# A change to a kernel

A Trainium2 kernel in raw Bass. Each change is traced through the code before it is run; then its result is given, and at the end why.

## The inputs

The reference program's inputs, by name, type and shape:

~~~text
x: float32 [2, 2048, 512]
cond_1024: float32 [2, 512]
L0_cond_W1: float32 [512, 512]
L0_cond_b1: float32 [512]
L0_cond_W2: float32 [512, 512]
L0_cond_b2: float32 [512]
L1_cond_W_z: float32 [512, 512]
L1_cond_U_z: float32 [512, 512]
L1_cond_C_z: float32 [512, 512]
L1_cond_b_z: float32 [512]
L1_cond_W_r: float32 [512, 512]
L1_cond_U_r: float32 [512, 512]
L1_cond_C_r: float32 [512, 512]
L1_cond_b_r: float32 [512]
L1_cond_W: float32 [512, 512]
L1_cond_U: float32 [512, 512]
L1_cond_C: float32 [512, 512]
L1_cond_b: float32 [512]
~~~

## The kernel

This version passes the check below.

~~~python
from contextlib import ExitStack
import concourse.bass as bass
from concourse import mybir
ALU = mybir.AluOpType
ACT = mybir.ActivationFunctionType
F32 = mybir.dt.float32
F16 = mybir.dt.float16
I32 = mybir.dt.int32
AX_X = mybir.AxisListType.X
RMAX = bass.bass_isa.ReduceOp.max
P = 128
R, Z, H = 0, 1, 2
H_SCALE = 2.0 ** 13
EXP_MASK = 0x7F800000
def gru_kernel(nc, x, cond, W1, b1, W2, b2, W_z, U_z, C_z, b_z, W_r, U_r, C_r, b_r, W, U, C, b, out):
    B, T, D = x.shape
    K = D // P
    S = K * B
    HC = K // 2
    HS = S // 2
    TB = P // B
    NB = T // TB
    G = 3
    GM = G * K
    PARTS = 2
    ADDENDS = (2 * PARTS + 1, 2 * PARTS + 1, PARTS + 1)
    STEP, RUN, WIDE = 3, 8, 32
    SLOT = WIDE + RUN
    PITCH = HS * STEP
    KEEP, NEW = 0, PARTS
    BODY = TB // GM
    TURN = TB - GM * BODY
    assert BODY > K and TURN >= 3
    with ExitStack() as ctx:
        def sb(name, shape, dt=F32):
            return ctx.enter_context(nc.sbuf_tensor(name, shape, dt))
        def psum(name):
            return ctx.enter_context(nc.psum_tensor(name, [P, 512], F32))
        ident = sb("ident", [P, P])
        w_in = sb("w_in", [P, GM, K, P])
        w_stage = sb("w_stage", [P, K, P])
        u_raw = sb("u_raw", [P, G, K, D])
        u_part = sb("u_part", [P, G, PARTS, K, D], F16)
        c_in = sb("c_in", [P, G, K, D])
        mlp_w = sb("mlp_w", [P, 2, K, D])
        mlp_wT = sb("mlp_wT", [P, 2, K, D])
        condT = sb("condT", [P, K, B])
        bias_in = sb("bias_in", [P, 5, K])
        mlp_pre = sb("mlp_pre", [P, 2, S])
        mlp_tanh = sb("mlp_tanh", [P, 2, S])
        mlp_sig = sb("mlp_sig", [P, 2, S])
        hidden = sb("hidden", [P, S])
        gate2 = sb("gate2", [P, S])
        v_raw = sb("v_raw", [P, G, S])
        v_bias = sb("v_bias", [P, GM, B])
        u_max = sb("u_max", [P, G])
        u_all = sb("u_all", [P, G])
        u_lim = sb("u_lim", [P, G])
        u_pow = sb("u_pow", [P, G])
        u_inv = sb("u_inv", [P, G])
        u_scale = sb("u_scale", [P, G])
        pre_scale = sb("pre_scale", [P, G])
        tanh_scale = sb("tanh_scale", [P, G])
        x_tok = sb("x_tok", [P, D])
        y_next = sb("y_next", [P, S, TB])
        y_cur = sb("y_cur", [P, S, TB])
        xp = sb("xp", [P, GM, 2 * TB, B])
        hist = sb("hist", [P, S, 2 * TB])
        oT = sb("oT", [P, S, TB])
        o_tok = sb("o_tok", [P, D])
        r_scan = sb("r_scan", [P, S, STEP])
        n_scan = sb("n_scan", [P, S, STEP])
        h_cur, z_mul = r_scan[:, :, STEP - 1], n_scan[:, :, STEP - 1]
        h_part = sb("h_part", [P, 2 * 2 * PARTS * PITCH + RUN], F16)
        rh_part = sb("rh_part", [P, 2 * PARTS * PITCH + RUN], F16)
        th_z = sb("th_z", [P, S])
        z_keep = sb("z_keep", [P, S])
        keep = sb("keep", [P, S])
        zn = sb("zn", [P, S])
        ps_z, ps_x, ps_o, ps_p = (psum(f"ps_{n}") for n in ("z", "x", "o", "p"))
        pair_r, pair_h = (ctx.enter_context(nc.psum_tensor(f"pair_{n}", [P, 2, 512], F32)) for n in "rh")
        ps_r, ps_h = ([pair[:, hf, :] for hf in range(2)] for pair in (pair_r, pair_h))
        SUM = 256
        def cols(bank, g, m0, m1):
            runs = bank[:, SLOT * m0:SLOT * m1].rearrange("p (m a c) -> p m a c", c=RUN, m=m1 - m0)
            return runs[:, :, SLOT // RUN - ADDENDS[g]:, STEP - 1:STEP * B:STEP]
        names = ("ld_misc ld_mlp ld_u ld_c ld_w ident_zero ident_ok "
                 "mlp_tr mlp_ev mlp1_mm mlp1_pre mlp1_th mlp1_sig mlp1_h mlp2_mm mlp2_pre mlp2_th mlp2_sig gate_ok "
                 "v_mm v_raw_ok v_ok umax_ok uall_ok upow scale_ok uhi u_ok w_ok "
                 "x_in x_tr y_ok y_copied proj0_mm proj0_ok wst_in proj_mm o_sum o_tr o_ev out_st "
                 "seed0 r_seeded h0_ready r0_mm r1_mm z_mm z_keep h_ok h0_mm h1_mm r0_sum r1_sum z_sum h0_sum h1_sum r0_th r1_th z_th h0_th h1_th "
                 "rhi0 rhi1 rh0 rh1 keep_ok nhi0 nhi1 hs0 hs1 zn_ok copied scan_zero rh_zero")
        s = {n: ctx.enter_context(nc.semaphore("s_" + n)) for n in names.split()}
        block = ctx.enter_context(nc.Block())
        chunked = lambda w: w.rearrange("(c p) n -> p c n", p=P)
        kb = lambda a: a.rearrange("p (k b) -> p k b", b=B)
        UG, WG, CG = (U_r, U_z, U), (W_r, W_z, W), (C_r, C_z, C)
        half = (slice(0, HS), slice(HS, S))
        by_half = lambda a: a.rearrange("p (h s) -> p h s", h=2)
        def part_of(parts, count, hf, part):
            at = (hf * count + part) * PITCH
            return parts[:, at:at + PITCH]
        def place(parts, count, hf, part, step=STEP - 1):
            return part_of(parts, count, hf, part).rearrange("p (s c) -> p s c", c=STEP)[:, :, step]
        def keep_place(low):
            both = h_part[:, 0:2 * 2 * PARTS * PITCH].rearrange("p (h a s c) -> p h a s c", h=2, a=2 * PARTS, c=STEP)
            return both[:, :, KEEP + low, :, STEP - 1]
        BYTES = 16 * B
        @block.sync
        def _(sp):
            xb = [x[bb].rearrange("(n t) d -> n t d", t=TB) for bb in range(B)]
            ob = [out[bb].rearrange("(n t) d -> n t d", t=TB) for bb in range(B)]
            def load_x(n):
                for bb in range(B):
                    sp.dma_start(x_tok[bb * TB:(bb + 1) * TB, :], xb[bb][n]).then_inc(s["x_in"], 16)
            def store_out(n):
                for bb in range(B):
                    sp.dma_start(ob[bb][n], o_tok[bb * TB:(bb + 1) * TB, :]).then_inc(s["out_st"], 16)
            for n, w in enumerate((W1, W2)):
                sp.dma_start(mlp_w[:, n], chunked(w)).then_inc(s["ld_mlp"], 16)
            for k in range(K):
                sp.dma_start(condT[:, k, :], cond[:, k * P:(k + 1) * P].rearrange("b p -> p b"),
                             allow_slow_non_contiguous=True).then_inc(s["ld_misc"], 16)
            for n, v in enumerate((b1, b2, b_r, b_z, b)):
                sp.dma_start(bias_in[:, n, :], v.rearrange("(c p) -> p c", p=P),
                             allow_slow_non_contiguous=True).then_inc(s["ld_misc"], 16)
            load_x(0)
            for n, w in enumerate(UG):
                sp.dma_start(u_raw[:, n], chunked(w)).then_inc(s["ld_u"], 16)
            for n, w in enumerate(WG):
                for m in range(K):
                    sp.dma_start(w_in[:, n * K + m], chunked(w)[:, :, m * P:(m + 1) * P]).then_inc(s["ld_w"], 16)
            for n, w in enumerate(CG):
                sp.dma_start(c_in[:, n], chunked(w)).then_inc(s["ld_c"], 16)
            sp.wait_ge(s["x_tr"], 1)
            load_x(1)
            sp.wait_ge(s["w_ok"], G)
            with sp.Fori(0, NB) as n:
                sp.wait_ge(s["x_tr"], sp.snap(n + 2))
                load_x(sp.snap((n + 2) % NB))
                sp.wait_ge(s["o_ev"], sp.snap(n + 1))
                store_out(sp.snap((n + (NB - 1)) % NB))
                with sp.Fori(0, GM) as i:
                    sp.wait_ge(s["proj_mm"], sp.snap(n * GM + i + 1))
                    sp.dma_start(w_stage[:, :, :], w_in[:, i]).then_inc(s["wst_in"], 16)
            sp.wait_ge(s["o_ev"], NB + 1)
            store_out(NB - 1)
            sp.wait_ge(s["x_in"], BYTES * (NB + 2))
            sp.wait_ge(s["out_st"], BYTES * (NB + 2))
        @block.gpsimd
        def _(pool):
            nc.gpsimd.memset(ident[:, :], 0.0).then_inc(s["ident_zero"], 1)
            pool.wait_ge(s["ident_zero"], 1)
            nc.gpsimd.affine_select(out=ident[:, :], in_=ident[:, :], compare_op=ALU.not_equal, fill=1.0,
                                    base=0, pattern=[[-1, P]], channel_multiplier=1).then_inc(s["ident_ok"], 1)
            nc.gpsimd.memset(r_scan[:, :, :], 0.0)
            nc.gpsimd.memset(n_scan[:, :, :], 0.0)
            nc.gpsimd.memset(rh_part[:, :], 0.0).then_inc(s["rh_zero"], 1)
            nc.gpsimd.memset(h_part[:, :], 0.0).then_inc(s["scan_zero"], 1)
            pool.wait_ge(s["rh_zero"], 1)
            for hf in range(2):
                for step in range(STEP - 1):
                    nc.gpsimd.memset(place(rh_part, PARTS, hf, 0, step), -1.0)
            nc.gpsimd.memset(hist[:, :, TB:2 * TB], 0.0)
            nc.gpsimd.memset(y_cur[:, :, :], 0.0)
            pool.wait_ge(s["scan_zero"], 1)
            for hf in range(2):
                nc.gpsimd.memset(place(h_part, 2 * PARTS, hf, NEW, 0), -1.0).then_inc(s[f"hs{hf}"], 1)
            nc.gpsimd.memset(xp[:, :, TB:2 * TB, :], 0.0).then_inc(s["h0_ready"], 1)
            pool.wait_ge(s["umax_ok"], G)
            nc.gpsimd.partition_all_reduce(u_all[:, :], u_max[:, :], P, RMAX).then_inc(s["uall_ok"], 1)
        @block.tensor
        def _(pe):
            pe.wait_ge(s["ident_ok"], 1)
            def transpose_block(bank, src):
                for c in range(K):
                    last = nc.tensor.transpose(bank[:, c * P:(c + 1) * P], src(c), ident[:, :])
                return last
            pe.wait_ge(s["ld_mlp"], 16 * 2)
            for n in range(2):
                for ki in range(K):
                    i = n * K + ki
                    if i >= 2:
                        pe.wait_ge(s["mlp_ev"], i - 1)
                    transpose_block((ps_x, ps_p)[i % 2],
                                    lambda c: mlp_w[:, n, c, ki * P:(ki + 1) * P]).then_inc(s["mlp_tr"], 1)
            pe.wait_ge(s["ld_misc"], 16 * (5 + K))
            pe.wait_ge(s["mlp_ev"], 2 * K)
            def small_product(bank, col, weight, rhs):
                for m in range(K):
                    for k in range(K):
                        last = nc.tensor.matmul(bank[:, col + m * B:col + (m + 1) * B], weight[:, k, m * P:(m + 1) * P],
                                                rhs[:, k, :], start=(k == 0), stop=(k == K - 1))
                return last
            small_product(ps_o, 0, mlp_wT[:, 0], condT).then_inc(s["mlp1_mm"], 1)
            pe.wait_ge(s["mlp1_h"], 1)
            small_product(ps_o, 0, mlp_wT[:, 1], kb(hidden[:, :])).then_inc(s["mlp2_mm"], 1)
            pe.wait_ge(s["x_in"], BYTES)
            transpose_block(ps_x, lambda c: x_tok[:, c * P:(c + 1) * P]).then_inc(s["x_tr"], 1)
            def projection(bank, col, weight, k):
                return nc.tensor.matmul(bank[:, col:col + P], weight[:, k, :],
                                        y_next[:, k * B:(k + 1) * B, :].rearrange("p b t -> p (b t)"),
                                        start=(k == 0), stop=(k == K - 1))
            pe.wait_ge(s["w_ok"], G)
            pe.wait_ge(s["y_ok"], 2)
            pe.wait_ge(s["gate_ok"], 1)
            for g, bank in enumerate((ps_x, ps_o, ps_p)):
                for m in range(K):
                    for k in range(K):
                        last = projection(bank, m * P, w_in[:, g * K + m], k)
                last.then_inc(s["proj0_mm"], 1)
            pe.wait_ge(s["ld_c"], 16 * G)
            for g in range(G):
                last = small_product(ps_z, g * S, c_in[:, g], condT)
            last.then_inc(s["v_mm"], 1)
            pe.wait_ge(s["u_ok"], G)
            pe.wait_ge(s["seed0"], G)
            pe.wait_ge(s["h0_ready"], 1)
            def tile_product(bank, m, g, gm, k, parts, first):
                n = ADDENDS[g] - 1
                at = k // HC * n * PITCH + k % HC * B * STEP
                runs = parts[:, at:at + n * PITCH].rearrange("p (a c) -> p a c", c=PITCH)[:, :, 0:RUN]
                moving = runs.unsqueeze(1).broadcast_to([P, WIDE // (n * RUN), n, RUN])
                for part in range(PARTS):
                    last = nc.tensor.matmul(bank[:, SLOT * m:SLOT * m + WIDE].rearrange("p (r a c) -> p r a c", a=n, c=RUN),
                                            u_part[:, g, part, k, gm * P:(gm + 1) * P], moving,
                                            start=first and part == 0, stop=False, skip_group_check=True)
                return last
            def staggered(banks, g, parts, src, name, t1):
                def product(mh, m, k):
                    return tile_product(banks[mh], m, g, mh * HC + m, k, parts, k == 0 and m == 0)
                first, second = ([(m, k) for m in range(HC) for k in range(kh * HC, (kh + 1) * HC)] for kh in range(2))
                ahead = 3 if g == R else 2
                pe.wait_ge(s[src + "0"], t1)
                for m, k in first:
                    product(0, m, k)
                for m, k in first[:ahead]:
                    product(1, m, k)
                pe.wait_ge(s[src + "1"], t1)
                for m, k in second:
                    last = product(0, m, k)
                last.then_inc(s[name + "0_mm"], 1)
                for m, k in first[ahead:] + second:
                    last = product(1, m, k)
                last.then_inc(s[name + "1_mm"], 1)
            def steps(t0, count, proj=None, turn=None):
                for u in range(count):
                    t1 = pe.snap(t0 + (u + 1))
                    pe.wait_ge(s["r_seeded"], t1)
                    staggered(ps_r, R, h_part, "hs", "r", t1)
                    for m in range(K):
                        for k in range(K):
                            last = tile_product(ps_z, m, Z, m, k, h_part, k == 0 and m == 0)
                    last.then_inc(s["z_mm"], 1)
                    staggered(ps_h, H, rh_part, "rh", "h", t1)
                    if proj is not None:
                        if u == 0:
                            pe.wait_ge(s["wst_in"], proj[0])
                            pe.wait_ge(s["y_ok"], proj[1])
                        if u < K:
                            last = projection(ps_p, 0, w_stage, u)
                        if u == K - 1:
                            last.then_inc(s["proj_mm"], 1)
                    if turn is not None and u == 0:
                        pe.wait_ge(s["x_in"], turn[0])
                        transpose_block(ps_x, lambda c: x_tok[:, c * P:(c + 1) * P]).then_inc(s["x_tr"], 1)
                    if turn is not None and u == 2:
                        put_out(turn[1])
            def put_out(nb):
                pe.wait_ge(s["o_sum"], nb * 2 if isinstance(nb, int) else pe.snap(nb * 2))
                transpose_block(ps_o, lambda c: oT[:, c * B:(c + 1) * B, :].rearrange("p b t -> p (b t)"))\
                    .then_inc(s["o_tr"], 1)
            with nc.Fori(0, NB, engines=[mybir.EngineType.PE], hint_back_edge=True) as n:
                nb = pe.snap(n + 1)
                steps(pe.snap(n * TB), TURN, turn=(pe.snap(n * BYTES + 2 * BYTES), nb))
                y_count = pe.snap(n * 2 + 4)
                with pe.Fori(0, GM) as i:
                    steps(pe.snap(n * TB + i * BODY + TURN), BODY, proj=(pe.snap((n * GM + i + 1) * 16), y_count))
            put_out(NB + 1)
        @block.scalar
        def _(act):
            A = nc.scalar.activation
            act.sem_inc(s["out_st"], BYTES)
            for n, nm in enumerate(("mlp1", "mlp2")):
                act.wait_ge(s[nm + "_pre"], 1)
                A(mlp_tanh[:, n, :], mlp_pre[:, n, :], ACT.Tanh, scale=0.5).then_inc(s[nm + "_th"], 1)
            act.wait_ge(s["scale_ok"], 1)
            for g in range(G):
                A(u_part[:, g, 0], u_raw[:, g], ACT.Copy, scale=u_scale[:, g:g + 1]).then_inc(s["uhi"], 1)
            def seed(banks, g, at):
                src = xp[:, g * K:(g + 1) * K, at, :]
                if g == Z:
                    return A(cols(banks, Z, 0, K)[:, :, ADDENDS[Z] - 1, :], src, ACT.Copy)
                to = banks[:, :, 0:SLOT * HC].rearrange("p h (m c) -> p h m c", c=SLOT)
                return A(to[:, :, :, WIDE + STEP - 1:WIDE + STEP * B:STEP],
                         src.rearrange("p (h m) b -> p h m b", h=2), ACT.Copy)
            act.wait_ge(s["h0_ready"], 1)
            act.wait_ge(s["proj0_ok"], 2 * G)
            for g, banks in ((R, pair_r), (Z, ps_z), (H, pair_h)):
                seed(banks, g, 0).then_inc(s["seed0"], 1)
            act.sem_inc(s["r_seeded"], 1)
            scale_reg = [act.alloc_register(f"tanh_scale_{g}") for g in range(G)]
            for g in range(G):
                act.reg_load(scale_reg[g], tanh_scale[0:1, g:g + 1].bitcast(I32))
            def tanh(to, bank, g, n, wait, t1, done):
                act.wait_ge(s[wait], t1)
                A(to, bank[:, SUM:SUM + n], ACT.Tanh, scale=scale_reg[g]).then_inc(s[done], 1)
            def steps(t0, count, ring, turn=None):
                for u in range(count):
                    t1 = act.snap(t0 + (u + 1))
                    prv = act.snap(ring + (u - 1) if u else (ring + (2 * TB - 1)) % (2 * TB))
                    nxt = act.snap(ring + (u + 1) if u < count - 1 else (ring + count) % (2 * TB))
                    for hf in range(2):
                        tanh(r_scan[:, half[hf], 1], ps_r[hf], R, HS, f"r{hf}_sum", t1, f"r{hf}_th")
                    A(hist[:, :, bass.ds(prv, 1)], h_cur.unsqueeze(2), ACT.Copy)
                    tanh(th_z[:, :], ps_z, Z, S, "z_sum", t1, "z_th")
                    act.wait_ge(s["z_th"], t1)
                    A(z_keep[:, :], th_z[:, :], ACT.Copy, scale=-0.5, bias=0.5).then_inc(s["z_keep"], 1)
                    A(z_mul, th_z[:, :], ACT.Copy, scale=H_SCALE / 2, bias=H_SCALE / 2)
                    tanh(n_scan[:, half[0], 1], ps_h[0], H, HS, "h0_sum", t1, "h0_th")
                    seed(pair_r, R, nxt).then_inc(s["r_seeded"], 1)
                    seed(ps_z, Z, nxt)
                    tanh(n_scan[:, half[1], 1], ps_h[1], H, HS, "h1_sum", t1, "h1_th")
                    seed(pair_h, H, nxt)
                    if turn is not None and u in (1, 2):
                        act.wait_ge(s["o_sum"], act.snap(turn * 2 + (u - 2)))
                        A(y_cur[:, half[u - 1], :], y_next[:, half[u - 1], :], ACT.Copy).then_inc(s["y_copied"], 1)
                    if turn is not None and u == 3:
                        put_out(turn)
            def put_out(nb):
                act.wait_ge(s["o_tr"], nb)
                act.wait_ge(s["out_st"], nb * BYTES if isinstance(nb, int) else act.snap(nb * BYTES))
                A(o_tok[:, :], ps_o[:, :], ACT.Copy).then_inc(s["o_ev"], 1)
            with act.Fori(0, NB) as n:
                steps(act.snap(n * TB), TURN, act.snap((n % 2) * TB), act.snap(n + 1))
                with act.Fori(0, GM) as i:
                    steps(act.snap(n * TB + i * BODY + TURN), BODY, act.snap((n % 2) * TB + i * BODY + TURN))
            act.wait_ge(s["h_ok"], T)
            A(hist[:, :, (T - 1) % (2 * TB)], h_cur, ACT.Copy).then_inc(s["copied"], 1)
            put_out(NB + 1)
        @block.vector
        def _(dve):
            V = nc.vector
            for i in range(2 * K):
                dve.wait_ge(s["mlp_tr"], i + 1)
                V.tensor_copy(mlp_wT[:, i // K, i % K, :], (ps_x, ps_p)[i % 2][:, :]).then_inc(s["mlp_ev"], 1)
            dve.wait_ge(s["ld_misc"], 16 * (5 + K))
            def bcast(v):
                return v.unsqueeze(2).broadcast_to([P, K, B])
            def mlp_layer(n):
                nm = ("mlp1", "mlp2")[n]
                dve.wait_ge(s[nm + "_mm"], 1)
                V.tensor_tensor(kb(mlp_pre[:, n, :]), kb(ps_o[:, 0:S]), bcast(bias_in[:, n, :]),
                                ALU.add).then_inc(s[nm + "_pre"], 1)
                dve.wait_ge(s[nm + "_th"], 1)
                V.tensor_scalar(mlp_sig[:, n, :], mlp_tanh[:, n, :], 0.5, 0.5, ALU.mult, ALU.add).then_inc(s[nm + "_sig"], 1)
                dve.wait_ge(s[nm + "_sig"], 1)
                if n == 0:
                    dve.wait_ge(s["mlp1_pre"], 1)
                    V.tensor_tensor(hidden[:, :], mlp_pre[:, 0, :], mlp_sig[:, 0, :], ALU.mult).then_inc(s["mlp1_h"], 1)
                else:
                    V.tensor_scalar(gate2[:, :], mlp_sig[:, 1, :], 2.0, None, ALU.add).then_inc(s["gate_ok"], 1)
            dve.wait_ge(s["ld_u"], 16 * G)
            for g in range(G):
                V.tensor_reduce(u_max[:, g:g + 1], u_raw[:, g].rearrange("p k n -> p (k n)"), AX_X, ALU.max,
                                apply_absolute_value=True).then_inc(s["umax_ok"], 1)
            mlp_layer(0)
            dve.wait_ge(s["uall_ok"], 1)
            V.tensor_scalar(u_lim[:, :], u_all[:, :], 1e-20, 1e20, ALU.max, ALU.min).then_inc(s["upow"], 1)
            dve.wait_ge(s["upow"], 1)
            V.tensor_scalar(u_pow[:, :].bitcast(I32), u_lim[:, :].bitcast(I32), EXP_MASK, None,
                            ALU.bitwise_and).then_inc(s["upow"], 1)
            dve.wait_ge(s["upow"], 2)
            V.tensor_scalar(u_inv[:, :].bitcast(I32), u_pow[:, :].bitcast(I32), EXP_MASK, None,
                            ALU.bitwise_xor).then_inc(s["upow"], 1)
            for g in range(G):
                V.tensor_scalar(tanh_scale[:, g:g + 1], u_pow[:, g:g + 1], 2.0 ** -28, None, ALU.mult)
            dve.wait_ge(s["upow"], 3)
            for g in range(G):
                V.tensor_scalar(pre_scale[:, g:g + 1], u_inv[:, g:g + 1], 2.0 ** (27 if g == H else 26), None, ALU.mult)
            V.tensor_scalar(u_scale[:, :], u_inv[:, :], 2.0 ** 13, None, ALU.mult).then_inc(s["scale_ok"], 1)
            dve.wait_ge(s["ld_w"], 16 * GM)
            dve.wait_ge(s["scale_ok"], 1)
            for g in range(G):
                wg = w_in[:, g * K:(g + 1) * K].rearrange("p m k n -> p (m k n)")
                V.tensor_scalar(wg, wg, pre_scale[:, g:g + 1], None, ALU.mult).then_inc(s["w_ok"], 1)
            mlp_layer(1)
            dve.wait_ge(s["gate_ok"], 1)
            def make_y(part, nb, n=None):
                dve.wait_ge(s["x_tr"], nb)
                if n is not None:
                    dve.wait_ge(s["y_copied"], dve.snap(n * 2 + (part + 1)))
                V.tensor_tensor(y_next[:, half[part], :], ps_x[:, :].rearrange("p (c t) -> p c t", t=TB)[:, half[part], :],
                                gate2[:, half[part]].unsqueeze(2).broadcast_to([P, HS, TB]), ALU.mult).then_inc(s["y_ok"], 1)
            for part in range(2):
                make_y(part, 1)
            for g in range(G):
                dve.wait_ge(s["uhi"], g + 1)
                flat = lambda a: a.rearrange("p k n -> p (k n)")
                V.scalar_tensor_tensor(flat(u_part[:, g, 1]), flat(u_raw[:, g]), u_scale[:, g:g + 1],
                                       flat(u_part[:, g, 0]), ALU.mult, ALU.subtract).then_inc(s["u_ok"], 1)
            dve.wait_ge(s["v_mm"], 1)
            for g in range(G):
                last = V.tensor_tensor(kb(v_raw[:, g, :]), kb(ps_z[:, g * S:(g + 1) * S]), bcast(bias_in[:, 2 + g, :]), ALU.add)
            last.then_inc(s["v_raw_ok"], 1)
            dve.wait_ge(s["v_raw_ok"], 1)
            for g in range(G):
                last = V.tensor_scalar(v_bias[:, g * K:(g + 1) * K, :], kb(v_raw[:, g, :]), pre_scale[:, g:g + 1], None, ALU.mult)
            last.then_inc(s["v_ok"], 1)
            dve.wait_ge(s["v_ok"], 1)
            for g, bank in enumerate((ps_x, ps_o, ps_p)):
                dve.wait_ge(s["proj0_mm"], g + 1)
                src = bank[:, :].rearrange("p (m b t) -> p m t b", b=B, t=TB)
                for bb in range(B):
                    V.tensor_tensor(xp[:, g * K:(g + 1) * K, 0:TB, bb], src[:, :, :, bb],
                                    v_bias[:, g * K:(g + 1) * K, bb:bb + 1].broadcast_to([P, K, TB]),
                                    ALU.add).then_inc(s["proj0_ok"], 1)
            dve.wait_ge(s["h0_ready"], 1)
            dve.sem_inc(s["proj_mm"], 1)
            def total(bank, g, m, done):
                return V.tensor_reduce(bank[:, SUM:SUM + m * B].rearrange("p (m b) -> p m b", b=B),
                                       cols(bank, g, 0, m).rearrange("p m a b -> p m b a"), AX_X, ALU.add).then_inc(s[done], 1)
            def step(t1, proj):
                def low(parts, count, hi, hf, factors, done):
                    V.tensor_tensor_scan(part_of(parts, count, hf, hi + 1), factors[:, half[hf]].rearrange("p s c -> p (s c)"),
                                         part_of(parts, count, hf, hi), 0.0, ALU.mult, ALU.subtract).then_inc(s[done], 1)
                def gated_high(hf):
                    dve.wait_ge(s[f"r{hf}_th"], t1)
                    V.scalar_tensor_tensor(place(rh_part, PARTS, hf, 0), r_scan[:, half[hf], 1], 1.0,
                                           h_cur[:, half[hf]], ALU.add, ALU.mult).then_inc(s[f"rhi{hf}"], 1)
                def gated_low(hf):
                    dve.wait_ge(s[f"rhi{hf}"], t1)
                    low(rh_part, PARTS, 0, hf, r_scan, f"rh{hf}")
                for hf in range(2):
                    dve.wait_ge(s[f"r{hf}_mm"], t1)
                    total(ps_r[hf], R, HC, f"r{hf}_sum")
                for hf in range(2):
                    gated_high(hf)
                    gated_low(hf)
                dve.wait_ge(s["z_mm"], t1)
                total(ps_z, Z, K, "z_sum")
                if proj is not None:
                    store_projection(*proj)
                dve.wait_ge(s["h0_mm"], t1)
                total(ps_h[0], H, HC, "h0_sum")
                dve.wait_ge(s["z_keep"], t1)
                V.tensor_tensor(keep_place(0), by_half(z_keep[:, :]), by_half(h_cur), ALU.mult)
                V.tensor_tensor(keep[:, :], z_keep[:, :], h_cur, ALU.mult).then_inc(s["keep_ok"], 1)
                def keep_low():
                    dve.wait_ge(s["keep_ok"], t1)
                    V.tensor_tensor(keep_place(1), by_half(keep[:, :]), keep_place(0), ALU.subtract)
                def new_high(hf):
                    dve.wait_ge(s[f"h{hf}_th"], t1)
                    V.tensor_tensor(place(h_part, 2 * PARTS, hf, NEW), z_mul[:, half[hf]],
                                    n_scan[:, half[hf], 1], ALU.mult).then_inc(s[f"nhi{hf}"], 1)
                def new_low(hf):
                    dve.wait_ge(s[f"nhi{hf}"], t1)
                    low(h_part, 2 * PARTS, NEW, hf, n_scan, f"hs{hf}")
                dve.wait_ge(s["h1_mm"], t1)
                total(ps_h[1], H, HC, "h1_sum")
                new_high(0)
                keep_low()
                new_low(0)
                new_high(1)
                new_low(1)
                V.tensor_tensor(zn[:, :], z_mul, n_scan[:, :, 1], ALU.mult).then_inc(s["zn_ok"], 1)
                dve.wait_ge(s["zn_ok"], t1)
                V.tensor_tensor(h_cur, keep[:, :], zn[:, :], ALU.add).then_inc(s["h_ok"], 1)
            def store_projection(i, ring):
                V.tensor_tensor(xp[:, i, bass.ds(ring, TB), :].rearrange("p t b -> p b t"),
                                ps_p[:, 0:P].rearrange("p (b t) -> p b t", t=TB),
                                v_bias[:, i, :].unsqueeze(2).broadcast_to([P, B, TB]), ALU.add)
            def make_out(part, ring):
                V.scalar_tensor_tensor(oT[:, half[part], :], hist[:, half[part], bass.ds(ring, TB)], 1.0 / H_SCALE,
                                       y_cur[:, half[part], :], ALU.mult, ALU.add).then_inc(s["o_sum"], 1)
            def steps(t0, count, proj=None, turn=None):
                for u in range(count):
                    step(dve.snap(t0 + (u + 1)), proj if u == K else None)
                    if turn is not None and u < 2:
                        make_out(u, turn[0])
                    if turn is not None and u >= 2:
                        make_y(u - 2, turn[2], turn[1])
            with dve.Fori(0, NB) as n:
                other = dve.snap(((n + 1) % 2) * TB)
                steps(dve.snap(n * TB), TURN, turn=(other, n, dve.snap(n + 2)))
                with dve.Fori(0, GM) as i:
                    steps(dve.snap(n * TB + i * BODY + TURN), BODY, proj=(i, other))
            dve.wait_ge(s["copied"], 1)
            for part in range(2):
                make_out(part, (NB - 1) % 2 * TB)
_INS = ["x", "cond_1024", "L0_cond_W1", "L0_cond_b1", "L0_cond_W2", "L0_cond_b2",
        "L1_cond_W_z", "L1_cond_U_z", "L1_cond_C_z", "L1_cond_b_z",
        "L1_cond_W_r", "L1_cond_U_r", "L1_cond_C_r", "L1_cond_b_r",
        "L1_cond_W", "L1_cond_U", "L1_cond_C", "L1_cond_b"]
def kernel(**inputs):
    import numpy as _np
    import concourse.bacc as _bacc
    from concourse import mybir as _mybir
    from concourse.bass_utils import run_bass_kernel_spmd as _run
    nc = _bacc.Bacc("TRN2", target_bir_lowering=False, num_devices=1)
    arrays, args = {}, []
    for name in _INS:
        a = _np.ascontiguousarray(inputs[name])
        arrays[f"in_{name}"] = a
        args.append(nc.dram_tensor(f"in_{name}", a.shape, _mybir.dt.from_np(a.dtype), kind="ExternalInput").ap())
    shape = inputs["x"].shape
    args.append(nc.dram_tensor("out_dram", shape, _mybir.dt.float32, kind="ExternalOutput").ap())
    gru_kernel(nc, *args)
    r = _run(nc, [arrays], core_ids=[0])
    return r.results[0]["out_dram"]
~~~

## The check

Each version is built for the chip and then run in the instruction-level simulator with its race detector on. The run must end, and the outputs must be finite and agree with the reference within bounds. A version can fail by a data race, a semaphore race, a deadlock, NaN or inf, wrong values, a read of memory that it has not written, or a refusal by the build. The simulator fills memory that was never written with NaN and refuses most reads of bytes that still belong to an earlier tile.

## Change 1, to the kernel above

~~~diff
--- before.py
+++ after.py
@@ -24,9 +24,9 @@
     GM = G * K
     PARTS = 2
     ADDENDS = (2 * PARTS + 1, 2 * PARTS + 1, PARTS + 1)
-    STEP, RUN, WIDE = 3, 8, 32
+    STEP, RUN, WIDE = 3, 12, 48
     SLOT = WIDE + RUN
-    PITCH = HS * STEP
+    PITCH = HS * STEP + RUN - B * STEP
     KEEP, NEW = 0, PARTS
     BODY = TB // GM
     TURN = TB - GM * BODY
@@ -87,7 +87,7 @@
         names = ("ld_misc ld_mlp ld_u ld_c ld_w ident_zero ident_ok "
                  "mlp_tr mlp_ev mlp1_mm mlp1_pre mlp1_th mlp1_sig mlp1_h mlp2_mm mlp2_pre mlp2_th mlp2_sig gate_ok "
                  "v_mm v_raw_ok v_ok umax_ok uall_ok upow scale_ok uhi u_ok w_ok "
-                 "x_in x_tr y_ok y_copied proj0_mm proj0_ok wst_in proj_mm o_sum o_tr o_ev out_st "
+                 "x_in x_tr y_ok y_copied proj0_mm proj0_ok wst_in proj_mm xp_ok o_sum o_tr o_ev out_st "
                  "seed0 r_seeded h0_ready r0_mm r1_mm z_mm z_keep h_ok h0_mm h1_mm r0_sum r1_sum z_sum h0_sum h1_sum r0_th r1_th z_th h0_th h1_th "
                  "rhi0 rhi1 rh0 rh1 keep_ok nhi0 nhi1 hs0 hs1 zn_ok copied scan_zero rh_zero")
         s = {n: ctx.enter_context(nc.semaphore("s_" + n)) for n in names.split()}
@@ -99,12 +99,12 @@
         by_half = lambda a: a.rearrange("p (h s) -> p h s", h=2)
         def part_of(parts, count, hf, part):
             at = (hf * count + part) * PITCH
-            return parts[:, at:at + PITCH]
+            return parts[:, at:at + HS * STEP]
         def place(parts, count, hf, part, step=STEP - 1):
             return part_of(parts, count, hf, part).rearrange("p (s c) -> p s c", c=STEP)[:, :, step]
         def keep_place(low):
             both = h_part[:, 0:2 * 2 * PARTS * PITCH].rearrange("p (h a s c) -> p h a s c", h=2, a=2 * PARTS, c=STEP)
-            return both[:, :, KEEP + low, :, STEP - 1]
+            return both[:, :, KEEP + low, 0:HS, STEP - 1]
         BYTES = 16 * B
         @block.sync
         def _(sp):
@@ -138,11 +138,11 @@
             with sp.Fori(0, NB) as n:
                 sp.wait_ge(s["x_tr"], sp.snap(n + 2))
                 load_x(sp.snap((n + 2) % NB))
-                sp.wait_ge(s["o_ev"], sp.snap(n + 1))
-                store_out(sp.snap((n + (NB - 1)) % NB))
                 with sp.Fori(0, GM) as i:
                     sp.wait_ge(s["proj_mm"], sp.snap(n * GM + i + 1))
                     sp.dma_start(w_stage[:, :, :], w_in[:, i]).then_inc(s["wst_in"], 16)
+                sp.wait_ge(s["o_ev"], sp.snap(n + 1))
+                store_out(sp.snap((n + (NB - 1)) % NB))
             sp.wait_ge(s["o_ev"], NB + 1)
             store_out(NB - 1)
             sp.wait_ge(s["x_in"], BYTES * (NB + 2))
@@ -305,14 +305,22 @@
             def tanh(to, bank, g, n, wait, t1, done):
                 act.wait_ge(s[wait], t1)
                 A(to, bank[:, SUM:SUM + n], ACT.Tanh, scale=scale_reg[g]).then_inc(s[done], 1)
-            def steps(t0, count, ring, turn=None):
+            def store_projection(i, ring, bb):
+                return A(xp[:, i, bass.ds(ring, TB), bb], ps_p[:, bb * TB:(bb + 1) * TB], ACT.Identity,
+                         bias=v_bias[:, i, bb:bb + 1])
+            def steps(t0, count, ring, turn=None, proj=None):
                 for u in range(count):
                     t1 = act.snap(t0 + (u + 1))
+                    if proj is not None and u == K:
+                        act.wait_ge(s["proj_mm"], act.snap(proj[2] + 2))
+                        store_projection(proj[0], proj[1], 0)
                     prv = act.snap(ring + (u - 1) if u else (ring + (2 * TB - 1)) % (2 * TB))
                     nxt = act.snap(ring + (u + 1) if u < count - 1 else (ring + count) % (2 * TB))
                     for hf in range(2):
                         tanh(r_scan[:, half[hf], 1], ps_r[hf], R, HS, f"r{hf}_sum", t1, f"r{hf}_th")
                     A(hist[:, :, bass.ds(prv, 1)], h_cur.unsqueeze(2), ACT.Copy)
+                    if proj is not None and u == K:
+                        store_projection(proj[0], proj[1], 1).then_inc(s["xp_ok"], 1)
                     tanh(th_z[:, :], ps_z, Z, S, "z_sum", t1, "z_th")
                     act.wait_ge(s["z_th"], t1)
                     A(z_keep[:, :], th_z[:, :], ACT.Copy, scale=-0.5, bias=0.5).then_inc(s["z_keep"], 1)
@@ -321,6 +329,8 @@
                     seed(pair_r, R, nxt).then_inc(s["r_seeded"], 1)
                     seed(ps_z, Z, nxt)
                     tanh(n_scan[:, half[1], 1], ps_h[1], H, HS, "h1_sum", t1, "h1_th")
+                    if proj is not None and u == K:
+                        act.wait_ge(s["xp_ok"], act.snap(proj[2] + 1))
                     seed(pair_h, H, nxt)
                     if turn is not None and u in (1, 2):
                         act.wait_ge(s["o_sum"], act.snap(turn * 2 + (u - 2)))
@@ -332,9 +342,11 @@
                 act.wait_ge(s["out_st"], nb * BYTES if isinstance(nb, int) else act.snap(nb * BYTES))
                 A(o_tok[:, :], ps_o[:, :], ACT.Copy).then_inc(s["o_ev"], 1)
             with act.Fori(0, NB) as n:
+                other = act.snap(((n + 1) % 2) * TB)
                 steps(act.snap(n * TB), TURN, act.snap((n % 2) * TB), act.snap(n + 1))
                 with act.Fori(0, GM) as i:
-                    steps(act.snap(n * TB + i * BODY + TURN), BODY, act.snap((n % 2) * TB + i * BODY + TURN))
+                    steps(act.snap(n * TB + i * BODY + TURN), BODY, act.snap((n % 2) * TB + i * BODY + TURN),
+                          proj=(i, other, act.snap(n * GM + i)))
             act.wait_ge(s["h_ok"], T)
             A(hist[:, :, (T - 1) % (2 * TB)], h_cur, ACT.Copy).then_inc(s["copied"], 1)
             put_out(NB + 1)
@@ -420,7 +432,7 @@
             def total(bank, g, m, done):
                 return V.tensor_reduce(bank[:, SUM:SUM + m * B].rearrange("p (m b) -> p m b", b=B),
                                        cols(bank, g, 0, m).rearrange("p m a b -> p m b a"), AX_X, ALU.add).then_inc(s[done], 1)
-            def step(t1, proj):
+            def step(t1):
                 def low(parts, count, hi, hf, factors, done):
                     V.tensor_tensor_scan(part_of(parts, count, hf, hi + 1), factors[:, half[hf]].rearrange("p s c -> p (s c)"),
                                          part_of(parts, count, hf, hi), 0.0, ALU.mult, ALU.subtract).then_inc(s[done], 1)
@@ -439,8 +451,6 @@
                     gated_low(hf)
                 dve.wait_ge(s["z_mm"], t1)
                 total(ps_z, Z, K, "z_sum")
-                if proj is not None:
-                    store_projection(*proj)
                 dve.wait_ge(s["h0_mm"], t1)
                 total(ps_h[0], H, HC, "h0_sum")
                 dve.wait_ge(s["z_keep"], t1)
@@ -466,16 +476,12 @@
                 V.tensor_tensor(zn[:, :], z_mul, n_scan[:, :, 1], ALU.mult).then_inc(s["zn_ok"], 1)
                 dve.wait_ge(s["zn_ok"], t1)
                 V.tensor_tensor(h_cur, keep[:, :], zn[:, :], ALU.add).then_inc(s["h_ok"], 1)
-            def store_projection(i, ring):
-                V.tensor_tensor(xp[:, i, bass.ds(ring, TB), :].rearrange("p t b -> p b t"),
-                                ps_p[:, 0:P].rearrange("p (b t) -> p b t", t=TB),
-                                v_bias[:, i, :].unsqueeze(2).broadcast_to([P, B, TB]), ALU.add)
             def make_out(part, ring):
                 V.scalar_tensor_tensor(oT[:, half[part], :], hist[:, half[part], bass.ds(ring, TB)], 1.0 / H_SCALE,
                                        y_cur[:, half[part], :], ALU.mult, ALU.add).then_inc(s["o_sum"], 1)
-            def steps(t0, count, proj=None, turn=None):
+            def steps(t0, count, turn=None):
                 for u in range(count):
-                    step(dve.snap(t0 + (u + 1)), proj if u == K else None)
+                    step(dve.snap(t0 + (u + 1)))
                     if turn is not None and u < 2:
                         make_out(u, turn[0])
                     if turn is not None and u >= 2:
@@ -484,7 +490,7 @@
                 other = dve.snap(((n + 1) % 2) * TB)
                 steps(dve.snap(n * TB), TURN, turn=(other, n, dve.snap(n + 2)))
                 with dve.Fori(0, GM) as i:
-                    steps(dve.snap(n * TB + i * BODY + TURN), BODY, proj=(i, other))
+                    steps(dve.snap(n * TB + i * BODY + TURN), BODY)
             dve.wait_ge(s["copied"], 1)
             for part in range(2):
                 make_out(part, (NB - 1) % 2 * TB)
~~~

### Trace

1. The hunks in order.
- Constants: `RUN` 8→12, `WIDE` 32→48, so `SLOT` 40→60. `PITCH` gains `RUN - B * STEP`. Touches `h_part`, `rh_part` and banks `pair_r`, `pair_h`, `ps_z`.
- Names: new semaphore `xp_ok`.
- `part_of` returns `HS * STEP` columns; `keep_place` slices `0:HS`.
- Sync: the `o_ev` wait and `store_out` move behind the `w_stage` loop.
- Scalar: new `store_projection` (two Identity activations, `ps_p` to `xp`), with waits on `proj_mm` and `xp_ok`.
- Scalar loop: `other` and `proj=(i, other, n*GM+i)` are passed.
- Vector: its `store_projection` and the `proj` arguments are removed.

2. Sizes. The run lengths fit B=2: TB=64. With D=512: K=4, S=8, HC=2, HS=4, GM=12, BODY=5, TURN=4. `PITCH` = 12+12-6 = 18. `h_part` has 8*18+12 = 156 columns and `rh_part` 4*18+12 = 84. The names written inside a part are 12 columns wide, so columns 12..17 of each pitch are padding.

3. Does `tile_product` stay in bounds? For R and Z, n=4. At k=3, `at` = 72+6 = 78 and the slice is 78:150, inside 156. The runs start at 78, 96, 114, 132 and the last ends at 144. For H, n=2, `at` = 36+6 = 42 and the slice is 42:78, inside 84. The broadcast count `WIDE // (n*RUN)` is 48/48 = 1 and 48/24 = 2, so 48 moving columns match 48 output columns.

4. Who writes the padding? For k=1 a run reads columns 6..17 of a part, and 12..17 are padding. `memset(h_part[:, :], 0.0)` and the one on `rh_part` cover all of it, and PE waits `h0_ready`, which follows them on Pool. The memsets and the `h0_ready` instruction touch all partitions alike; on one Q7 core the order holds, and completion needs all cores. No NaN enters. The reads now also stop short of the next part, so k=1 no longer looks into the other half.

5. `keep_place`: 144 columns divide as h=2, a=4, s=6, c=3. With `0:HS` the shape is [P,2,4], equal to `by_half` of eight columns. Half 1, part 0 starts at 72 in both helpers. The addresses agree. The scan takes 12 elements of input, output and factors. Closed.

6. PSUM columns. Slot m starts at 60m; matmuls write 60m..60m+47. `seed` for R and H writes 60m+48+2 and 60m+48+5. `cols` views five runs of 12 and takes elements 2 and 5: run 4 is the seed. For H the first run is 5-3 = 2, giving runs 2, 3 and 4, so the second copy of both parts plus the seed. Four slots end at 240, below `SUM` = 256. The first matmul per bank clears the written-bits and later ones overwrite clear columns, while the seeds are data and stay, as the Trainium skill's PSUM page states for `first_mm`. One bank is 512 columns, so nothing crosses.

7. Sync reorder: can it stall? At n=0, `x_tr` ≥ 2 comes from the turn's u=0. The loads of `w_stage` need `proj_mm` ≥ 1..12; 1 is the Vector `sem_inc`, 12 comes from PE trip i=10. Then `o_ev` ≥ 1, produced at turn u=3, where `out_st` ≥ BYTES is met by the initial increment. At n=1 `put_out` needs `out_st` ≥ 2*BYTES, supplied by the store issued at the end of n=0. That store depends only on n=0 events. PE's transpose at n=1 needs three loads of x: the third was issued at the start of n=0. No cycle. At the end, `put_out(NB+1)` needs (NB+1)*BYTES: initial plus NB stores. The rewrite of block NB-1 is therefore ordered after its first, dummy store. `o_tok` is likewise rewritten only after its store.

8. `proj_mm` on ACT. After PE trip j = n*GM+i the value is j+2. ACT waits `proj[2] + 2` = j+2: 2 on the first trip, 8 at j=6, 13 at j=11. Could Vector's increment meet a wait meant for PE's? PE's first increment follows `wst_in` ≥ 16, whose load follows `proj_mm` ≥ 1, which only Vector supplies. Ordered.

9. Can ACT's wait before the r tanh of u=4 deadlock? PE increments at u=3 after its h products. These need `rh` from step 3, hence `r_th` of step 3, which ACT has already issued. The `wst_in` wait was at u=0 and its DMA waits only for j+1. Nothing in the chain needs ACT's step 4. Closed.

10. `ps_p` reuse. ACT reads it at u=4, when PE makes no projection (`u < K`). PE next writes at u=0 of the next trip, after the h products, which wait on `rh1`, from ACT's r tanh of that step. The skill's TensorE page calls ACT's queue strict FIFO, and both reads precede those increments: `xp_ok` was waited on in between. No other engine touches `ps_p` then. At the first trip, Vector's read of the initial projection is behind `proj0_ok`, awaited by ACT before `seed0`, awaited by PE.

11. Operands. Source `ps_p[:, bb*TB:(bb+1)*TB]` is [P,64] and the destination `xp[:, i, ds(ring,TB), bb]` is [P,64] at stride 2 in SBUF, fp32. Layout (b t) equals the removed view. The bias is a [P,1] SBUF pointer at a register-held index; the skill's ScalarE page allows pointer bias but does not say whether its address may come from a register. This stays a residual build risk. `v_bias` is written before `v_ok`, which Vector awaits before `proj0_ok`, and ACT waits for all six. Identity computes x + bias, the former addition.

12. `xp` read after write on ACT. At trip 11, u=4, `nxt` = (ring+5)%128 = the start of `other`. Seed R reads gates 0..3 and Z 4..7, written in trips 0..7, each followed by a wait on `xp_ok` ≥ j+1. Seed H reads rows 8..11, and row 11 was written in this very step. The line `act.wait_ge(s["xp_ok"], act.snap(proj[2] + 1))` stands right before `seed(pair_h, H, nxt)`; the value is 12 at n=0, matching twelve increments. The bb=0 write carries no increment; it precedes bb=1 and a tanh on the FIFO queue. In-order completion covers it.

13. `xp` write after earlier access. The overwritten half was read only by ACT seeds of the previous block. At n=0 it is Pool's memset, behind `h0_ready`. At n=1 it is Vector's initial rows, behind `proj0_ok`. Closed.

14. The removed Vector block carried no wait or increment, and `z_sum` and `h0_sum` do not rest on it. `y_next` is rewritten after `x_tr`, which PE issues behind all projections. SBUF grows by about 150 bytes a partition.

15. Weighing. No certain fault was found. The riskiest access is seed H at trip 11, closed by the `xp_ok` wait. What remains is the register-indexed bias and ACT's extra register values, which the printed lines do not settle. A pass is the forecast.

Verdict before the run: it passes the check (chance of passing: 84 in 100).

### Result

The version passed the check.

## Why change 1 passed

A near version failed with a data race:

~~~text
RaceCondition: Single-core race (core 0)
READ(rh_part) without proper synchronization with prior op WRITE(rh_part) which is DVE instruction #52, but this READ is only synchronized with DVE instructions through #51.
Prior Instruction I-1963 : DVE TensorScalarPtr wait:S[s_r1_th]>=R[DVE_tmp_1952] out=[dt.float16@rh_part_set+26:[[60, 128], [3, 4]]] in=[dt.float32@r_scan_set+13:[[24, 128], [3, 4]], 1, dt.float32@r_scan_set+14:[[24, 128], [3, 4]]] op0=AluOpType.add reverse0=False op1=AluOpType.mult reverse1=False apply_transpose=False is_tensor_scalar_addr=False is_scalar_tensor_tensor=True is_tensor_tensor_scan=False negate_second_output=False  update:S[s_rhi1]++1
[cut]
~~~

From that version to this one:

~~~diff
--- before.py
+++ after.py
@@ -27,5 +27,5 @@
     STEP, RUN, WIDE = 3, 12, 48
     SLOT = WIDE + RUN
-    PITCH = HS * STEP
+    PITCH = HS * STEP + RUN - B * STEP
     KEEP, NEW = 0, PARTS
     BODY = TB // GM
@@ -100,10 +100,10 @@
         def part_of(parts, count, hf, part):
             at = (hf * count + part) * PITCH
-            return parts[:, at:at + PITCH]
+            return parts[:, at:at + HS * STEP]
         def place(parts, count, hf, part, step=STEP - 1):
             return part_of(parts, count, hf, part).rearrange("p (s c) -> p s c", c=STEP)[:, :, step]
         def keep_place(low):
             both = h_part[:, 0:2 * 2 * PARTS * PITCH].rearrange("p (h a s c) -> p h a s c", h=2, a=2 * PARTS, c=STEP)
-            return both[:, :, KEEP + low, :, STEP - 1]
+            return both[:, :, KEEP + low, 0:HS, STEP - 1]
         BYTES = 16 * B
         @block.sync
~~~

The tightest place is the first batch of `staggered` for H. After `pe.wait_ge(s[src + "0"], t1)` PE reads half 0 of `rh_part` while Vector may still be writing half 1. At k=1 a run starts at column 6 of a part and takes `RUN` = 12 columns.

In the near version `PITCH` was 12. The run of half 0, part 1 covered columns 18..29 of `rh_part`, and half 1 begins at 24. `gated_high(1)` writes columns 26, 29, 32 and 35. The message names that write: `rh_part_set+26:[[60, 128], [3, 4]]`, updating `s_rhi1`, DVE #52, while the read is synchronized only through #51. The reading instruction is cut, but in the code the k=1 products are the only reads behind the wait on `rh0` alone that reach column 26.

`PITCH = HS * STEP + RUN - B * STEP` gives 18. The same run now covers 24..35 and half 1 begins at 36. For `h_part` the last half 0 run is 60..71 and half 1 begins at 72. The padding holds the zeros of the Pool memset.

In the first kernel `RUN` = 8 made the run 18..25. Columns 24 and 25 hold the constant -1.0, which `gated_high` never rewrites, so the overrun met no live write. The deciding rule, that a read must be ordered after any write of the bytes it covers, comes from the message; the ranges come from the code.

The trace in hindsight. The forecast was right. Step 4 touched the deciding place: "k=1 no longer looks into the other half". It gave no column sum across the halves and did not link it to the wait on `rh0` alone; step 15 ranked seed H at trip 11 as riskiest instead. Steps 3 and 5 supply the correct addresses, 36 and 72, for half 1. The pass settles the doubt of steps 11 and 15: the build takes the register-indexed `v_bias` pointer and the added ACT values. The hardware's own handling of that operand is not run.

To carry over. When a widened matmul run reads past its own columns, compute its last column against the start of the neighbouring half, and check which columns there are still being written under a semaphore the reader has not awaited.
